# A change to a kernel

A Trainium2 kernel in raw Bass. Each change is traced through the code before it is run; then its result is given, and at the end why.

## The inputs

From the reference program:

~~~python
kernel_name = 'mk_decoder_postln_d1_seqx_r4_3c2bed'
~~~

The reference program's inputs, by name, type and shape:

~~~text
x: float32 [1, 2048, 256]
ctx_1024: float32 [1, 1601, 256]
L0_attn_W_in: float32 [256, 256]
L0_attn_b_in: float32 [256]
L0_attn_log_A: float32 [16, 16]
L0_attn_B_p: float32 [16, 16]
L0_attn_C_p: float32 [16, 16]
L0_attn_W_out: float32 [256, 256]
L0_attn_b_out: float32 [256]
L0_attn_gamma: float32 [256]
L0_attn_beta: float32 [256]
L0_xattn_Wq: float32 [256, 512]
L0_xattn_Wk: float32 [256, 512]
L0_xattn_Wv: float32 [256, 512]
L0_xattn_Wo: float32 [512, 256]
L0_xattn_bo: float32 [256]
L0_ffn_router_w: float32 [16, 256]
L0_ffn_gate_up_proj: float32 [16, 256, 512]
L0_ffn_down_proj: float32 [16, 256, 256]
L0_ffn_shared_gate_w: float32 [1024, 256]
L0_ffn_shared_up_w: float32 [1024, 256]
L0_ffn_shared_down_w: float32 [256, 1024]
~~~

## The kernel

This version passes the check below. Parts that the changes do not touch are left out, as marked.

~~~python
from contextlib import ExitStack
import concourse.bass as bass
from concourse import mybir
F32 = mybir.dt.float32
F32R = mybir.dt.float32r
I32 = mybir.dt.int32
ALU = mybir.AluOpType
ACT = mybir.ActivationFunctionType
AX = mybir.AxisListType
P = 128
S, D = 2048, 256
TILES = S // P
DK = D // P
KEYS = 1601
KEYS_PAD = 1602
KT = (KEYS + P - 1) // P
LAST = KEYS - (KT - 1) * P
HEADS, DH = 8, 64
HID = HEADS * DH
PAIRS = HEADS // 2
QC = 512
CHUNKS = S // QC
QT = QC // P
EPS = 1e-5
TILE_U = 2 * QT
KC = [(0, 402), (402, 400), (802, 400), (1202, 400)]
def before_attention(nc, io, mem):
    K1, K2, V, ident = mem["K1"], mem["K2"], mem["V"], mem["ident"]
    with ExitStack() as ctx:
        def sb(name, shape, dt=F32):
            return ctx.enter_context(nc.sbuf_tensor(name, shape, dt))
        def sem(name):
            return ctx.enter_context(nc.semaphore(name))
        xT = sb("xT", [P, DK, S])
        z = xT[:, :, :].rearrange("p k (a n) -> p (k a) n", n=D)
        state = sb("state", [P, DK, S])
        xring = sb("xring", [P, 2, 4, D])
        w_in = sb("w_in", [P, DK, D])
        w_out = sb("w_out", [P, DK, D])
        ctxT = sb("ctxT", [P, DK, KEYS_PAD])
        wk = sb("wk", [P, DK, HID])
        wv = sb("wv", [P, DK, HID])
        cols = sb("cols", [P, 4, DK])
        rows = mem["x1"]
        decay = sb("decay", [P, 3, DK])
        bB = sb("bB", [P, DK])
        stats = sb("stats", [P, 4, 2, 6])
        mv = sb("mv", [P, 2, TILES, 2])
        ve = sb("ve", [P, 2, TILES])
        rstd = sb("rstd", [P, 2, TILES])
        mhalf = sb("mhalf", [P, 4])
        shift = sb("shift", [P, TILES])
        wq0 = sb("wq0", [P, DK, P])
        x1Tb = w_in[:, :, :].rearrange("p k (a n) -> p a k n", n=P)
        x1T, Q1, mxp, nm = mem["x1T"], mem["Q1"][0], mem["mxp"], mem["nm"]
        banks = [ctx.enter_context(nc.psum_tensor(f"bank_a{i}", [P, 512], F32)) for i in range(8)]
        d_x = [sem(f"d_xT{c}") for c in range(4)]
        d_win, d_rows = sem("d_win"), sem("d_rows")
        d_ident = sem("d_ident")
        d_ctx, d_wv = sem("d_ctx"), sem("d_wv")
        d_xring = [sem(f"d_xring{i}") for i in range(2)]
        d_dup0 = sem("d_dup0")
        d_dup = mem["d_dup"]
        d_x1 = sem("d_x1")
        d_x1T = [sem(f"d_x1T{i}") for i in range(2)]
        prep = sem("prep")
        a_exp = sem("a_exp")
        p_in, a_u, v_scan = sem("p_in"), sem("a_u"), sem("v_scan")
        p_out, v_z = sem("p_out"), sem("v_z")
        v_link = sem("v_link")
        v_mv1, v_mv2 = sem("v_mv1"), sem("v_mv2")
        g_const, g_link, g_xb, g_rstd1, g_rstd2 = sem("g_const"), sem("g_link"), sem("g_xb"), sem("g_rstd1"), sem("g_rstd2")
        v_b = sem("v_b")
        p_k, a_khi, v_klo = sem("p_k"), sem("a_khi"), sem("v_klo")
        p_v, a_v = sem("p_v"), sem("a_v")
        p_t, a_t = sem("p_t"), sem("a_t")
        g_x1b = sem("g_x1b")
        v_shift2, a_x1 = sem("v_shift2"), sem("a_x1")
        p_q0, a_q0, v_q0 = sem("p_q0"), sem("a_q0"), sem("v_q0")
        p_mx0, v_mx0, v_nm0 = sem("p_mx0"), sem("v_mx0"), sem("v_nm0")
        G = TILES // 4
        kunits = [(p, j) for p in range(PAIRS) for j in range(len(KC))]
        kv = ([("k", n) for n in range(4)] + [("v", n) for n in range(8)] + [("k", n) for n in range(4, 8)]
              + [u for n in range(4) for u in (("k", 8 + 2 * n), ("k", 9 + 2 * n), ("v", 8 + n))]
              + [("v", n) for n in range(12, KT)])
        PIECES = TILE_U * len(KC)
        THREE_FROM = 22
        def slots(out=None, key=None, val=None, norm_b=None, shifts=None, norm_c=None, tr=None, query=None, piece=None,
                  low=None):
            def do(f, n, end):
                if f and 0 <= n < end:
                    f(n)
            pieces = iter(range(PIECES))
            for t in range(len(kv) + 4):
                do(out, t, TILES)
                do(norm_b, t - 5, TILES)
                if t % 4 == 1:
                    do(shifts, (t - 9) // 4, G)
                do(norm_c, t - 10, TILES)
                do(tr, t - 12, TILES)
                if t == 16:
                    do(query, 0, 1)
                if t > 16:
                    do(piece, next(pieces, -1), PIECES)
                if t < len(kv):
                    kind, u = kv[t]
                    do(key if kind == "k" else val, u, 16)
                if t > 16:
                    do(piece, next(pieces, -1), PIECES)
                if t < len(kv) and kv[t][0] == "k":
                    do(low, kv[t][1], 16)
                if t >= THREE_FROM:
                    do(piece, next(pieces, -1), PIECES)
        block = ctx.enter_context(nc.Block())
        @block.sync
        def _(sp):
            sp.dma_start(w_in[:], io["w_inT"].rearrange("(k p) n -> p k n", p=P)).then_inc(d_win, 16)
            sp.dma_start(cols[:], io["cols"]).then_inc(d_win, 16)
            for c in range(4):
                sp.dma_start(xT[:, :, c * 512:(c + 1) * 512],
                             io["xT"].rearrange("(k p) n -> p k n", p=P)[:, :, c * 512:(c + 1) * 512]).then_inc(d_x[c], 16)
            sp.dma_start(w_out[:], io["w_outT"].rearrange("(k p) n -> p k n", p=P)).then_inc(d_rows, 16)
            for i, n in enumerate(("b_out", "gamma", "beta", "bo")):
                sp.dma_start(rows[:, i, :], io[n].partition_broadcast(P)).then_inc(d_rows, 16)
            sp.dma_start(wk[:], io["wk"].rearrange("(k p) n -> p k n", p=P)).then_inc(d_ctx, 16)
            sp.dma_start(ctxT[:], io["ctxT"].rearrange("(k p) n -> p k n", p=P)).then_inc(d_ctx, 16)
            def load_x(g):
                sp.dma_start(xring[:, g % 2], io["x"].rearrange("(t p) n -> p t n", p=P)[:, 4 * g:4 * g + 4, :]
                             ).then_inc(d_xring[g % 2], 16)
            load_x(0)
            sp.dma_start(wv[:], io["wv"].rearrange("(k p) n -> p k n", p=P)).then_inc(d_wv, 16)
            load_x(1)
            sp.dma_start(ident[:], io["ident"]).then_inc(d_ident, 16)
            sp.dma_start(wq0[:], io["wq"].rearrange("(k p) n -> p k n", p=P)[:, :, 0:P]).then_inc(d_ident, 16)
            def repeat_keys(p):
                sp.wait_ge(a_khi, 2 * len(KC) * (p + 1))
                for h in (2 * p, 2 * p + 1):
                    sp.dma_start(K1[DH:P, h, :].bitcast(F32), K1[0:DH, h, :].bitcast(F32)
                                 ).then_inc(d_dup if p else d_dup0, 16)
            def store_x1b(g):
                sp.wait_ge(g_x1b, g + 1)
                sp.dma_start(io["x1b"].rearrange("(t p) n -> p t n", p=P)[:, 4 * g:4 * g + 4, :],
                             z[:, 4 * g:4 * g + 4, :]).then_inc(d_x1, 16)
            repeat_keys(0)
            for g in (2, 3):
                sp.wait_ge(v_b, 4 * (g - 1))
                load_x(g)
            store_x1b(0)
            repeat_keys(1)
            store_x1b(1)
            repeat_keys(2)
            store_x1b(2)
            store_x1b(3)
            repeat_keys(3)
            sp.wait_ge(d_x1, 16 * G)
        @block.gpsimd
        def _(pool):
            pool.memset(mhalf[:], -0.5).then_inc(g_const, 1)
            pool.wait_ge(g_const, 1)
            pool.memset(K2[DH:DH + 1, :, :].bitcast(F32), 1.0).then_inc(g_const, 1)
            pool.wait_ge(g_const, 2)
            pool.wait_ge(d_rows, 80)
            links = [0]
            def link(ins):
                links[0] += 1
                ins.then_inc(g_link, 1)
                pool.wait_ge(g_link, links[0])
            def xb(g):
                pool.wait_ge(d_xring[g % 2], 16 * (g // 2 + 1))
                for t in range(4):
                    ins = pool.tensor_tensor(xring[:, g % 2, t], xring[:, g % 2, t], rows[:, 2, :], ALU.add)
                    ins.then_inc(g_xb, 1)
            def inverse(n, g, ready, done):
                pool.wait_ge(ready, 4 * (g + 1))
                link(pool.tensor_scalar(ve[:, n, 4 * g:4 * g + 4], mv[:, n, 4 * g:4 * g + 4, 1], EPS, None, ALU.add))
                pool.tensor_tensor(rstd[:, n, 4 * g:4 * g + 4], ve[:, n, 4 * g:4 * g + 4], mhalf[:], ALU.pow
                                   ).then_inc(done, 1)
            def x1b(g):
                pool.wait_ge(p_t, 4 * (g + 1))
                pool.wait_ge(a_x1, 4 * (g + 1))
                for t in range(4 * g, 4 * g + 4):
                    ins = pool.tensor_tensor(z[:, t, :], z[:, t, :], rows[:, 3, :], ALU.add)
                ins.then_inc(g_x1b, 1)
            def first(g):
                inverse(0, g, v_mv1, g_rstd1)
            def second(g):
                inverse(1, g, v_mv2, g_rstd2)
# ... lines 188 to 191 left out
        def _(act):
# ... lines 193 to 195 left out
            for n in range(8):
                c, e = n // 2, n % 2
                act.wait_ge(p_in, n + 1)
                act.activation(state[:, e, c * 512:(c + 1) * 512], banks[n % 2][:], ACT.Identity,
                               bias=bB[:, e:e + 1], scale=cols[:, 2, e:e + 1]).then_inc(a_u, 1)
            def key_high(n):
                p, j = kunits[n]
                k0, kn = KC[j]
                act.wait_ge(p_k, n + 1)
                for h in range(2):
                    act.activation(K1[0:DH, 2 * p + h, k0:k0 + kn], banks[4 + n % 2][DH * h:DH * h + DH, 0:kn],
                                   ACT.Copy).then_inc(a_khi, 1)
            def value(n):
                rows_n = P if n < KT - 1 else LAST
                act.wait_ge(p_v, n + 1)
                act.activation(V[0:rows_n, n, :], banks[6 + n % 2][0:rows_n, :], ACT.Copy).then_inc(a_v, 1)
            def transposed(t):
                act.wait_ge(p_t, t + 1)
                if t < QT:
                    act.activation(x1T[:, :, t * P:(t + 1) * P], banks[t % 2][:, 0:D].rearrange("p (k n) -> p k n", k=DK),
                                   ACT.Copy).then_inc(a_t, 1)
                    return
                if t >= QT + 2:
                    act.wait_ge(d_x1T[t % 2], 16 * ((t - QT) // 2))
                act.activation(x1Tb[:, t % 2], banks[t % 2][:, 0:D].rearrange("p (k n) -> p k n", k=DK),
                               ACT.Copy).then_inc(a_t, 1)
                act.wait_ge(a_t, t + 1)
                act.dma_start(io["x1T"].rearrange("(k p) n -> p k n", p=P)[:, :, t * P:(t + 1) * P],
                              x1Tb[:, t % 2]).then_inc(d_x1T[t % 2], 16)
            def norm_c(t):
                if t % 4 == 0:
                    act.wait_ge(v_shift2, t // 4 + 1)
                act.activation(z[:, t], z[:, t], ACT.Identity, bias=shift[:, t:t + 1], scale=rstd[:, 1, t:t + 1]
                               ).then_inc(a_x1, 1)
            def query_high(_):
                act.wait_ge(p_q0, 1)
                for h in range(2):
                    act.activation(Q1[0:DH, h], banks[2][DH * h:DH * h + DH, :], ACT.Copy).then_inc(a_q0, 1)
            slots(key=key_high, val=value, norm_c=norm_c, tr=transposed, query=query_high)
            act.wait_ge(d_x1T[0], 16 * (TILES - QT) // 2)
            act.wait_ge(d_x1T[1], 16 * (TILES - QT) // 2)
        @block.vector
        def _(dve):
            links = [0]
            def link(ins):
                links[0] += 1
                ins.then_inc(v_link, 1)
                dve.wait_ge(v_link, links[0])
# ... lines 244 to 262 left out
            def key_low(n):
                p, j = kunits[n]
                k0, kn = KC[j]
                dve.wait_ge(a_khi, 2 * (n + 1))
                for h in range(2):
                    dve.tensor_tensor(K2[0:DH, 2 * p + h, k0:k0 + kn], banks[4 + n % 2][DH * h:DH * h + DH, 0:kn],
                                      K1[0:DH, 2 * p + h, k0:k0 + kn].bitcast(F32), ALU.subtract).then_inc(v_klo, 1)
            def norm_a(t):
                if t == 0:
                    dve.wait_ge(d_rows, 80)
                dve.wait_ge(p_out, t + 1)
                dve.tensor_tensor(z[:, t], banks[2 + t % 2][:, 0:D], rows[:, 0, :], ALU.add).then_inc(v_z, 1)
                dve.wait_ge(v_z, t + 1)
                link(dve.bn_stats(stats[:, t % 4, 0, :], z[:, t]))
                dve.bn_aggr(mv[:, 0, t], stats[:, t % 4, 0, :]).then_inc(v_mv1, 1)
# ... lines 278 to 287 left out
            def shifts(g):
                dve.wait_ge(g_rstd2, g + 1)
                tiles = slice(4 * g, 4 * g + 4)
                dve.scalar_tensor_tensor(shift[:, tiles], mv[:, 1, tiles, 0], -1.0, rstd[:, 1, tiles], ALU.mult, ALU.mult
                                         ).then_inc(v_shift2, 1)
            def query_low(_):
                for h in range(2):
                    dve.wait_ge(a_q0, h + 1)
                    dve.tensor_tensor(Q1[DH:P, h], banks[2][DH * h:DH * h + DH, :], Q1[0:DH, h].bitcast(F32), ALU.subtract
                                      ).then_inc(v_q0, 1)
            def piece_maximum(n):
                dve.wait_ge(p_mx0, n + 1)
                u, j = n // len(KC), n % len(KC)
                dve.tensor_reduce(mxp[:, 0, u, j:j + 1], banks[2 + (n + 1) % 2][:, 0:KC[j][1]], AX.X, ALU.max
                                  ).then_inc(v_mx0, 1)
            slots(out=norm_a, low=key_low, norm_b=norm_b, shifts=shifts, query=query_low, piece=piece_maximum)
            dve.wait_ge(v_mx0, PIECES)
            dve.tensor_reduce(nm[:, 0], mxp[:, 0], AX.X, ALU.max, negate=True).then_inc(v_nm0, 1)
            dve.wait_ge(v_nm0, 1)
        @block.tensor
        def _(pe):
            for n in range(8):
# ... lines 310 to 315 left out
                for k in range(DK):
                    mm = pe.matmul(banks[n % 2][:], w_in[:, k, e * P:(e + 1) * P], xT[:, k, c * 512:(c + 1) * 512],
                                   start=(k == 0), stop=(k == DK - 1))
                mm.then_inc(p_in, 1)
            pe.wait_ge(prep, 5)
            pe.wait_ge(a_u, 8)
            def out_proj(t):
                pe.wait_ge(v_scan, 2 * (t // 4 + 1))
                if t >= 2:
                    pe.wait_ge(v_z, t - 1)
                for k in range(DK):
                    mm = pe.matmul(banks[2 + t % 2][:, 0:D], state[:, k, t * P:(t + 1) * P], w_out[:, k, :],
                                   start=(k == 0), stop=(k == DK - 1))
                mm.then_inc(p_out, 1)
            def key(n):
                p, j = kunits[n]
                k0, kn = KC[j]
                if n == 0:
                    pe.wait_ge(d_ctx, 32)
                if n >= 2:
                    pe.wait_ge(v_klo, 2 * (n - 1))
                for k in range(DK):
                    mm = pe.matmul(banks[4 + n % 2][:, 0:kn], wk[:, k, p * P:(p + 1) * P], ctxT[:, k, k0:k0 + kn],
                                   start=(k == 0), stop=(k == DK - 1))
                mm.then_inc(p_k, 1)
            def val(n):
                rows_n = P if n < KT - 1 else LAST
                if n == 0:
                    pe.wait_ge(d_wv, 16)
                if n >= 2:
                    pe.wait_ge(a_v, n - 1)
                for k in range(DK):
                    mm = pe.matmul(banks[6 + n % 2][0:rows_n, :], ctxT[:, k, n * P:n * P + rows_n], wv[:, k, :],
                                   start=(k == 0), stop=(k == DK - 1))
                mm.then_inc(p_v, 1)
            def transpose(t):
                if t == 0:
                    pe.wait_ge(d_ident, 32)
                pe.wait_ge(a_x1, t + 1)
                if t >= 2:
                    pe.wait_ge(a_t, t - 1)
                for k in range(DK):
                    mm = pe.transpose(banks[t % 2][:, k * P:(k + 1) * P], z[:, t, k * P:(k + 1) * P], ident[:])
                mm.then_inc(p_t, 1)
            def query(_):
                pe.wait_ge(a_t, QT)
                pe.wait_ge(v_z, TILES)
                for k in range(DK):
                    mm = pe.matmul(banks[2][:], wq0[:, k, :], x1T[:, k, :], start=(k == 0), stop=(k == DK - 1))
                mm.then_inc(p_q0, 1)
            def piece(n):
                u, j = n // len(KC), n % len(KC)
                h, i = u // QT, u % QT
                k0, kn = KC[j]
                if n == 0:
                    pe.wait_ge(v_q0, 2)
                    pe.wait_ge(d_dup0, 32)
                if n >= 2:
                    pe.wait_ge(v_mx0, n - 1)
                pe.matmul(banks[2 + (n + 1) % 2][:, 0:kn], Q1[:, h, i * P:(i + 1) * P], K1[:, h, k0:k0 + kn],
                          start=True, stop=True).then_inc(p_mx0, 1)
            slots(out=out_proj, key=key, val=val, tr=transpose, query=query, piece=piece)
STEP_MX = 1 + 2 * QT * len(KC)
CHUNK_MISC = 2 * PAIRS + 2
G_ADDS = KT - 1
DIVS = 8
LAST_V = (3, 5, 7, 9, 11, 12)
SEED = 1
DIVIDE_AFTER = (2, 4, 6, 9, 12, 15, 18, 21)
OUTPUT_AT = (9, 11)
RESIDUAL_AFTER = [3 * (t - 1) for t in OUTPUT_AT]
RING = 4
def attention(nc, io, mem):
    K1, K2, V, ident = mem["K1"], mem["K2"], mem["V"], mem["ident"]
    x1T, mxp, nm = mem["x1T"], mem["mxp"], mem["nm"]
    with ExitStack() as ctx:
        def sb(name, shape, dt=F32):
            return ctx.enter_context(nc.sbuf_tensor(name, shape, dt))
        def sem(name):
            return ctx.enter_context(nc.semaphore(name))
        wq = sb("wq", [P, DK, HID])
        wo = sb("wo", [P, PAIRS, D])
        x1 = mem["x1"]
        Q1 = [mem["Q1"][0], sb("Q1b", [P, 2, QC], F32R)]
        Q2 = sb("Q2", [P, 2, 2, QC], F32R)
        probs = sb("probs", [P, RING, 2 * QC])
        accG = sb("accG", [P, 2 * QC])
        accL = sb("accL", [P, 2 * QC])
        ones = sb("ones", [P, DH])
        o_raw = sb("o_raw", [P, QC])
        rsum = sb("rsum", [P, QC])
        oT = sb("oT", [P, PAIRS, QC])
        mrow = sb("mrow", [2 * QT, 2, P], F32R)
        st6 = sb("st6", [P, QT, 6])
        mv3 = sb("mv3", [P, QT, 2])
        ve3 = sb("ve3", [P, QT])
        rstd3 = sb("rstd3", [P, QT])
        eps3 = sb("eps3", [P, QT])
        mhalf3 = sb("mhalf3", [P, QT])
        st = [ctx.enter_context(nc.psum_tensor(f"st{i}", [P, 2 * QC], F32)) for i in range(2)]
        av = ctx.enter_context(nc.psum_tensor("av", [P, QC], F32))
        misc = ctx.enter_context(nc.psum_tensor("misc", [P, QC], F32))
        mx = [ctx.enter_context(nc.psum_tensor(f"mx{i}", [P, QC], F32)) for i in range(2)]
        d_wq = sem("d_wq")
        d_wo, d_x1Tc, d_x1c, d_x2 = sem("d_wo"), sem("d_x1Tc"), sem("d_x1c"), sem("d_x2")
        d_q2 = [sem(f"d_q2_{i}") for i in range(2)]
        d_m = [sem(f"d_m_{i}") for i in range(2)]
        p_q, a_hi, v_lo = sem("p_q"), sem("a_hi"), sem("v_lo")
        p_mx, v_mx, v_nm, p_mT, v_mT = sem("p_mx"), sem("v_mx"), sem("v_nm"), sem("p_mT"), sem("v_mT")
        p_qk = sem("p_qk")
        a_probs = sem("a_probs")
        p_pv = sem("p_pv")
        v_add, g_add = sem("v_add"), sem("g_add")
        a_av, p_sum, v_misc, v_o = sem("a_av"), sem("p_sum"), sem("v_misc"), sem("v_o")
        p_wo, v_r, v_mv3, g_rs3, v_x2 = sem("p_wo"), sem("v_r"), sem("v_mv3"), sem("g_rs3"), sem("v_x2")
        v_rsum = sem("v_rsum")
        v_stats = sem("v_stats")
        s_free = sem("s_free")
        v_link3, g_link3, g_ones = sem("v_link3"), sem("g_link3"), sem("g_ones")
        def rows_of(t):
            return P if t < KT - 1 else LAST
        def max_use(c, p):
            return c * CHUNK_MISC + (2 * p + 2 if p else 0)
        def sum_use(c, p):
            return c * CHUNK_MISC + (2 * p + 5 if p < PAIRS - 1 else CHUNK_MISC + 1)
        def out_use(c, a):
            return (c + 1) * CHUNK_MISC + 2 + a
        LAST_SUM_USE = CHUNKS * CHUNK_MISC
        def parity(p):
            return (p + 1) % 2
        block = ctx.enter_context(nc.Block())
        @block.sync
        def _(sp):
            def queries(F, par, n):
                sp.wait_ge(a_hi, (F + 1) * 2)
                sp.sem_inc(s_free, 1)
                if n:
                    sp.wait_ge(p_qk, SEED + (F - 1) * KT)
                sp.sem_inc(s_free, 1)
                sp.dma_start(Q2[0:DH, par].bitcast(F32), Q1[par][0:DH].bitcast(F32)).then_inc(d_q2[par], 16)
            def maxima(F, par):
                sp.wait_ge(v_mT, F + 1)
                sp.sem_inc(s_free, 1)
                for h in range(2):
                    sp.dma_start(Q2[DH:DH + 1, par, h, :].bitcast(F32), mrow[QT * h:QT * h + QT, par, :].bitcast(F32)
                                 ).then_inc(d_m[par], 16)
            def store(c):
                sp.wait_ge(v_x2, (c + 1) * QT)
                sp.sem_inc(s_free, 1)
                sp.dma_start(io["x2"].rearrange("(t p) n -> p t n", p=P)[:, bass.ds(c * QT, QT), :], x1[:]).then_inc(d_x2, 16)
                sp.sem_inc(s_free, 1)
            def chunk(c, first, last):
                for p in range(PAIRS):
                    F = c * PAIRS + (p + 1)
                    maxima(c * PAIRS + p, p % 2)
                    if not (last and p == PAIRS - 1):
                        queries(F, parity(p), True)
                    if p == PAIRS - 2 and not last:
                        sp.wait_ge(p_q, (c + 1) * PAIRS)
                        sp.sem_inc(s_free, 1)
                        sp.sem_inc(s_free, 1)
                        sp.dma_start(x1T[:], io["x1T"].rearrange("(k p) n -> p k n", p=P)[:, :, bass.ds((c + 1) * QC, QC)]
                                     ).then_inc(d_x1Tc, 16)
                    if p == 1 and not first:
                        store(c - 1)
                        sp.wait_ge(d_x2, c * 16)
                        sp.sem_inc(s_free, 1)
                        sp.dma_start(x1[:], io["x1b"].rearrange("(t p) n -> p t n", p=P)[:, bass.ds(c * QT, QT), :]
                                     ).then_inc(d_x1c, 16)
            queries(0, 0, False)
            sp.dma_start(wq[:], io["wq"].rearrange("(k p) n -> p k n", p=P)).then_inc(d_wq, 16)
            sp.dma_start(wo[:], io["wo"].rearrange("(k p) n -> p k n", p=P)).then_inc(d_wo, 16)
            sp.dma_start(x1[:], io["x1b"].rearrange("(t p) n -> p t n", p=P)[:, 0:QT, :]).then_inc(d_x1c, 16)
            chunk(0, True, False)
            with sp.Fori(1, CHUNKS - 1) as c:
                chunk(c, False, False)
            chunk(CHUNKS - 1, False, True)
            sp.wait_ge(p_qk, SEED + (CHUNKS * PAIRS - 1) * KT)
            for c in range(CHUNKS - 1):
                sp.dma_start(mem["x2"][:, c * QT:(c + 1) * QT], io["x2"].rearrange("(t p) n -> p t n", p=P)[:, c * QT:(c + 1) * QT, :]
                             ).then_inc(mem["d_x2i"][c], 16)
            for i, name in enumerate(("s_gateT", "s_upT")):
                sp.dma_start(mem["uncut"][:, i], io[name].rearrange("(k p) n -> p k n", p=P)).then_inc(mem["d_gu"], 16)
        @block.gpsimd
        def _(pool):
            pool.sem_inc(g_add, G_ADDS)
            pool.memset(ones[:], 1.0).then_inc(g_ones, 1)
            pool.wait_ge(g_ones, 1)
            pool.memset(mhalf3[:], -0.5).then_inc(g_ones, 1)
            pool.wait_ge(g_ones, 2)
            pool.memset(eps3[:], EPS).then_inc(g_ones, 1)
            pool.wait_ge(g_ones, 3)
            def inverse(c):
                pool.wait_ge(v_mv3, (c + 1) * QT)
                pool.tensor_tensor(ve3[:], mv3[:, :, 1], eps3[:], ALU.add).then_inc(g_link3, 1)
                pool.wait_ge(g_link3, c + 1)
                pool.tensor_tensor(rstd3[:], ve3[:], mhalf3[:], ALU.pow).then_inc(g_rs3, 1)
                pool.wait_ge(g_rs3, c + 1)
            def chunk(c, first, last):
                for p in range(PAIRS):
                    shared = LAST_V if last and p == PAIRS - 1 else ()
                    for n, t in enumerate(t for t in range(1, KT) if t not in shared):
                        if p == 0 and t == KT - 1 and not first:
                            inverse(c - 1)
                        r = rows_of(t)
                        pool.wait_ge(a_probs, (c * PAIRS + p) * KT + (2 + t + 1))
                        if n == 0:
                            pool.wait_ge(p_sum, SEED + c * PAIRS + p)
                            so_far = probs[:, (p * KT) % RING]
                        else:
                            so_far = accG
                            pool.wait_ge(g_add, (c * PAIRS + p) * G_ADDS + (G_ADDS + n))
                        pool.tensor_tensor(accG[0:r], so_far[0:r], probs[0:r, (p * KT + t) % RING], ALU.add).then_inc(g_add, 1)
            chunk(0, True, False)
# ... lines 530 to 533 left out
        def _(act):
            act.sem_inc(a_probs, 2)
            act.sem_inc(a_av, SEED)
            def q_high(F, par, h, n):
                act.wait_ge(p_q, F + 1)
                if n and h == 0:
                    act.wait_ge(p_qk, SEED + (F - 1) * KT)
                act.activation(Q1[par][0:DH, h], mx[par][DH * h:DH * h + DH, :], ACT.Copy).then_inc(a_hi, 1)
# ... lines 542 to 558 left out
            def copy_av(c, p):
                act.wait_ge(p_pv, (c * PAIRS + (p + 1)) * KT + RING)
                act.wait_ge(v_o, SEED + (c * PAIRS + p) * DIVS)
                act.activation(o_raw[:], av[:], ACT.Copy).then_inc(a_av, 1)
            def chunk(c, first, last):
                for p in range(PAIRS):
                    ahead = not (last and p == PAIRS - 1)
                    F = c * PAIRS + (p + 1)
                    if ahead:
                        q_high(F, parity(p), 0, True)
                        q_high(F, parity(p), 1, True)
                    if p > 0:
                        copy_av(c, p - 1)
                    elif not first:
                        copy_av(c - 1, PAIRS - 1)
                    for t in range(KT):
                        exp(c, p, t)
# ... lines 576 to 582 left out
        def _(dve):
            def q_low(F, par):
                for h in range(2):
                    dve.wait_ge(a_hi, F * 2 + (h + 1))
                    ins = dve.tensor_tensor(Q1[par][DH:P, h], mx[par][DH * h:DH * h + DH, :],
                                            Q1[par][0:DH, h].bitcast(F32), ALU.subtract).then_inc(v_lo, 1)
                dve.wait_ge(v_lo, F * 2 + 2)
                dve.sem_inc(v_mx, 1)
            def piece_maxima(F, par, between):
                for u in range(2 * QT):
                    for j, (k0, kn) in enumerate(KC):
                        n = len(KC) * u + j + 1
                        dve.wait_ge(p_mx, F * (STEP_MX - 1) + n)
                        dve.tensor_reduce(mxp[:, par, u, j:j + 1], mx[(par + n) % 2][:, 0:kn], AX.X, ALU.max
                                          ).then_inc(v_mx, 1)
                        if n in between:
                            between[n]()
                dve.wait_ge(v_mx, F * STEP_MX + STEP_MX)
                dve.tensor_reduce(nm[:, par], mxp[:, par], AX.X, ALU.max, negate=True).then_inc(v_nm, 1)
            def max_row(F, par):
                dve.wait_ge(p_mT, F + 1)
                dve.tensor_copy(mrow[:, par], misc[0:2 * QT, 0:P]).then_inc(v_mT, 1)
                dve.wait_ge(v_mT, F + 1)
                dve.sem_inc(v_misc, 1)
# ... lines 607 to 635 left out
            def norm(c):
                dve.wait_ge(g_rs3, c + 1)
                for i in range(QT):
                    dve.tensor_scalar(x1[:, i], x1[:, i], mv3[:, i, 0:1], rstd3[:, i:i + 1], ALU.subtract, ALU.mult
                                      ).then_inc(v_x2, 1)
            def chunk(c, first, last):
                for p in range(PAIRS):
                    ahead = not (last and p == PAIRS - 1)
                    F = c * PAIRS + (p + 1)
                    between = {}
                    if p or not first:
                        before = (c, p - 1) if p else (c - 1, PAIRS - 1)
                        for i, n in enumerate(DIVIDE_AFTER):
                            between[n] = lambda i=i: divide(*before, i)
                    if p == 1 and not first:
                        between[1] = lambda: norm(c - 1)
                    if p == 0 and not first:
                        for i, n in enumerate(RESIDUAL_AFTER):
                            between[n] = lambda i=i: (residual(c - 1, 2 * i, misc), residual(c - 1, 2 * i + 1, misc))
                    max_row(c * PAIRS + p, p % 2)
                    if p == 0 and first:
                        dve.sem_inc(v_misc, 3)
                    if ahead:
                        q_low(F, parity(p))
                        piece_maxima(F, parity(p), between)
                    else:
                        for n in sorted(between):
                            between[n]()
                        for n, t in enumerate(LAST_V):
                            r = rows_of(t)
                            dve.wait_ge(a_probs, (c * PAIRS + p) * KT + (2 + t + 1))
                            place = probs[0:r, (p * KT + t) % RING]
                            if n == 0:
                                dve.tensor_copy(accL[:], place).then_inc(v_add, 1)
                            else:
                                dve.wait_ge(v_add, n)
                                dve.tensor_tensor(accL[0:r], accL[0:r], place, ALU.add).then_inc(v_add, 1)
# ... lines 673 to 686 left out
        def _(pe):
# ... lines 688 to 692 left out
            def q_proj(pair, par):
                for k in range(DK):
                    mm = pe.matmul(mx[par][:], wq[:, k, pair * P:(pair + 1) * P], x1T[:, k, :],
                                   start=(k == 0), stop=(k == DK - 1))
                mm.then_inc(p_q, 1)
# ... lines 698 to 706 left out
            def max_transpose(c, p):
                pe.wait_ge(v_nm, c * PAIRS + (p + 1))
                pe.wait_ge(v_misc, SEED + max_use(c, p))
                pe.transpose(misc[0:2 * QT, 0:P], nm[:, p % 2], ident[:]).then_inc(p_mT, 1)
            def scores_1(c, p, t):
                g, r = p * KT + t, rows_of(t)
                pe.wait_ge(a_probs, c * PAIRS * KT + (g + 1))
                for h in range(2):
                    pe.matmul(st[g % 2][0:r, h * QC:(h + 1) * QC], K1[:, 2 * p + h, t * P:t * P + r], Q1[p % 2][:, h],
                              start=True, stop=False)
# ... lines 717 to 746 left out
                    for h in range(2):
                        mm = pe.matmul(misc[h * DH:(h + 1) * DH, :], ones[:], acc[:, h * QC:(h + 1) * QC],
                                       start=acc is parts[0], stop=acc is parts[-1])
                mm.then_inc(p_sum, 1)
            def output(c, a):
                pe.wait_ge(d_wo, 16)
                pe.wait_ge(v_misc, SEED + out_use(c, a))
                pe.wait_ge(v_o, SEED + (c * PAIRS + PAIRS) * DIVS)
                for i in (2 * a, 2 * a + 1):
                    for p in range(PAIRS):
                        mm = pe.matmul(misc[:, (i % 2) * D:(i % 2 + 1) * D], oT[:, p, i * P:(i + 1) * P], wo[:, p, :],
                                       start=(p == 0), stop=(p == PAIRS - 1))
                    mm.then_inc(p_wo, 1)
            def last_output(end):
                steps = CHUNKS * PAIRS
                if not end:
                    pe.wait_ge(v_o, SEED + (steps - 1) * DIVS)
                    pe.wait_ge(v_mx, steps * STEP_MX)
                for i in range(QT):
                    if end:
                        pe.wait_ge(v_o, SEED + (steps - 1) * DIVS + (i + 1) * DIVS // QT)
                    for p in ((PAIRS - 1,) if end else range(PAIRS - 1)):
                        mm = pe.matmul(mx[i // 2][:, (i % 2) * D:(i % 2 + 1) * D], oT[:, p, i * P:(i + 1) * P], wo[:, p, :],
                                       start=(p == 0 and i % 2 == 0), stop=end, skip_group_check=True)
                    if end:
                        mm.then_inc(p_wo, 1)
            def chunk(c, first, last):
                for p in range(PAIRS):
                    ahead = not (last and p == PAIRS - 1)
                    F, pair, par = c * PAIRS + (p + 1), (p + 1) % PAIRS, parity(p)
                    before = (c, p - 1) if p else None if first else (c - 1, PAIRS - 1)
                    use = F * STEP_MX
                    done = [0]
                    def next_piece():
                        done[0] += 1
                        if ahead and done[0] < STEP_MX:
                            max_scores(F, pair, par, use, done[0])
                    scores_1(c, p, 0)
                    max_transpose(c, p)
                    scores_1(c, p, 1)
                    if ahead:
                        pe.wait_ge(v_mx, use - 1)
                        if first and p == 0:
                            pe.wait_ge(d_wq, 16)
                            pe.wait_ge(mem["d_dup"], (HEADS - 2) * 16)
                        if pair == 0:
                            pe.wait_ge(d_x1Tc, (c + 1) * 16)
                        q_proj(pair, par)
                    if before:
                        values(*before, KT - 1)
                    scores_2(c, p, 0)
                    scores_2(c, p, 1)
                    if before:
                        sums(*before, sum_use(*before))
                    values(c, p, 0)
                    for t in range(2, KT):
                        scores_1(c, p, t)
                        next_piece()
                        scores_2(c, p, t)
                        next_piece()
                        values(c, p, t - 1)
                        next_piece()
                        if p == 0 and not first and t in OUTPUT_AT:
                            output(c - 1, OUTPUT_AT.index(t))
            pe.wait_ge(g_ones, 1)
            chunk(0, True, False)
            with pe.Fori(1, CHUNKS - 1) as c:
                chunk(c, False, False)
            chunk(CHUNKS - 1, False, True)
            values(CHUNKS - 1, PAIRS - 1, KT - 1)
            last_output(False)
            sums(CHUNKS - 1, PAIRS - 1, LAST_SUM_USE, shared=True)
            last_output(True)
EXPERTS, FE = 16, 256
SF = 1024
FK = SF // P
ETILES = TILES + EXPERTS - 1
GRID_REV, GRID_THR, GRID_J, GRID_ID = 0, EXPERTS, EXPERTS + TILES, EXPERTS + TILES + ETILES
GRID = GRID_ID + TILES
ROW = D + 1
ZT = 4
def route_and_share(nc, io, mem):
    x2, pos, te, ident = mem["x2"], mem["pos"], mem["te"], mem["ident"]
    w_gate_up, w_down = mem["w_gate_up"], mem["w_down"]
    with ExitStack() as ctx:
        def sb(name, shape, dt=F32):
            return ctx.enter_context(nc.sbuf_tensor(name, shape, dt))
        def sem(name):
            return ctx.enter_context(nc.semaphore(name))
# ... lines 836 to 848 left out
        top = sb("top", [P, TILES])
# ... lines 850 to 865 left out
        bt = [ctx.enter_context(nc.psum_tensor(f"bt{i}", [P, 512], F32)) for i in range(2)]
        bg = [ctx.enter_context(nc.psum_tensor(f"bg{i}", [P, 512], F32)) for i in range(2)]
        bu = [ctx.enter_context(nc.psum_tensor(f"bu{i}", [P, 512], F32)) for i in range(2)]
        br = ctx.enter_context(nc.psum_tensor("br", [P, 512], F32))
        bp = ctx.enter_context(nc.psum_tensor("bp", [P, 512], F32))
# ... lines 871 to 882 left out
        LOGITS_AT = {0: 0, 2: 1, 4: 2, 6: 3}
        lgT = work[0:EXPERTS, :, :, :].rearrange("p a t n -> p (a t n)")
        def bank_of(t):
            return (bt[0], bt[1], br, bp)[t] if t < QT else bt[t % 2]
        def tiles_at(f):
            return [t for t in (QT + 2 * f, QT + 2 * f + 1) if t < TILES]
# ... lines 889 to 901 left out
            def load_gate_up(e):
                sp.dma_start(w_gate_up[:, e * DK:(e + 4) * DK, :],
                             io["gate_up"].rearrange("e (k p) n -> p (e k) n", p=P)[:, e * DK:(e + 4) * DK, :]
                             ).then_inc(mem["d_experts"], 16)
# ... lines 906 to 959 left out
            def cut_high(f):
                act.wait_ge(d_gu, 32)
                for n in range(2):
                    act.activation(wgu[n][0][:, :, f * P:(f + 1) * P], uncut[n][:, :, f * P:(f + 1) * P], ACT.Copy
                                   ).then_inc(a_whi, 1)
            def copy_transposed(tiles):
                for t in tiles:
                    act.wait_ge(p_tr, t + 1)
                    act.activation(x2T[0][:, :, t * P:(t + 1) * P], bank_of(t)[:, 0:D].rearrange("p (k n) -> p k n", k=DK),
                                   ACT.Copy).then_inc(a_tr, 1)
# ... lines 970 to 995 left out
            def step(ins):
                n_route[0] += 1
                ins.then_inc(v_route, 1)
                dve.wait_ge(v_route, n_route[0])
            def by_tile(ap):
                return ap.unsqueeze(2).to_broadcast([P, TILES, EXPERTS])
            def by_expert(ap, n=TILES):
                return ap.unsqueeze(1).to_broadcast([P, n, EXPERTS])
# ... lines 1004 to 1017 left out
            def count():
                dve.wait_ge(p_px, 1)
                dve.wait_ge(g_zero, 4)
                for t in range(TILES):
                    step(dve.tensor_tensor(carry[:, t + 1], bp[:, 256 + t * EXPERTS:256 + (t + 1) * EXPERTS], carry[:, t],
                                           ALU.add))
# ... lines 1024 to 1037 left out
            def experts():
                tiles = grid[:, GRID_J:GRID_J + ETILES].unsqueeze(2).to_broadcast([P, ETILES, EXPERTS])
                step(dve.tensor_tensor(cmpj[:], by_expert(incl[:], ETILES), tiles, ALU.is_le))
                step(dve.tensor_reduce(tef[:, 0], cmpj[:], AX.X, ALU.add))
                step(dve.tensor_scalar(tef[:, 1], tef[:, 0], float(EXPERTS - 1), None, ALU.min))
                step(dve.tensor_copy(te[:], tef[:, 1]))
            def hidden(c, f):
                dve.wait_ge(a_silu, c * FK + (f + 1))
                dve.tensor_tensor(hT[:, f], hT[:, f], bu[f % 2][:], ALU.mult).then_inc(v_h, 1)
# ... lines 1047 to 1053 left out
            def x_low(tiles):
                for t in tiles:
                    dve.wait_ge(a_tr, t + 1)
                    tile = slice(t * P, (t + 1) * P)
                    dve.tensor_tensor(x2T[1][:, :, tile], bank_of(t)[:, 0:D].rearrange("p (k n) -> p k n", k=DK),
                                      x2T[0][:, :, tile].bitcast(F32), ALU.subtract).then_inc(v_xlo, 1)
            def w_low(f):
                for n in range(2):
                    cols = slice(f * P, (f + 1) * P)
                    dve.wait_ge(a_whi, 2 * f + n + 1)
                    dve.tensor_tensor(wgu[n][1][:, :, cols], uncut[n][:, :, cols], wgu[n][0][:, :, cols].bitcast(F32),
                                      ALU.subtract).then_inc(v_wlo, 1)
# ... lines 1066 to 1175 left out
UNROLL = 6
TURNS = (ETILES - 1) // UNROLL
def experts(nc, io, mem):
    base, pos, te, ident = mem["x2"], mem["pos"], mem["te"], mem["ident"]
    w_gate_up, w_down = mem["w_gate_up"], mem["w_down"]
    with ExitStack() as ctx:
        def sb(name, shape, dt=F32):
            return ctx.enter_context(nc.sbuf_tensor(name, shape, dt))
        def sem(name):
            return ctx.enter_context(nc.semaphore(name))
# ... lines 1186 to 1201 left out
        bx = [ctx.enter_context(nc.psum_tensor(f"bx{i}", [P, 512], F32)) for i in range(2)]
        bgu = [ctx.enter_context(nc.psum_tensor(f"bgu{i}", [P, 512], F32)) for i in range(2)]
        bh = [ctx.enter_context(nc.psum_tensor(f"bh{i}", [P, 512], F32)) for i in range(2)]
        by = [ctx.enter_context(nc.psum_tensor(f"by{i}", [P, 512], F32)) for i in range(2)]
# ... lines 1206 to 1219 left out
            def load(j, r):
                sp.dma_start(xs[:, r], xs_rows[:, bass.ds(j, 1), :].squeeze(1)).then_inc(d_xs[r], 16)
# ... lines 1222 to 1264 left out
            def inverse(g):
                pool.wait_ge(v_mv4, 4 * (g + 1))
                pool.tensor_tensor(ve4[:, 4 * g:4 * g + 4], mv4[:, 4 * g:4 * g + 4, 1], eps4[:], ALU.add).then_inc(g_l4, 1)
                pool.wait_ge(g_l4, g + 1)
                pool.tensor_tensor(rstd4[:, 4 * g:4 * g + 4], ve4[:, 4 * g:4 * g + 4], mhalf4[:], ALU.pow).then_inc(g_r4, 1)
# ... lines 1270 to 1273 left out
            def copy_x(j, r):
                act.wait_ge(p_x, j + 1)
                act.activation(xsT[:, r], bx[r % 2][:, 0:D], ACT.Copy).then_inc(a_x, 1)
            def gate(j, r):
                act.wait_ge(p_e, j + 1)
                act.activation(sil[:, r], bgu[r % 2][:, 0:FE], ACT.Silu).then_inc(a_s, 1)
# ... lines 1280 to 1297 left out
            def product(j, r):
                dve.wait_ge(a_s, j + 1)
                dve.tensor_tensor(h[:, r], sil[:, r], bgu[r % 2][:, FE:2 * FE], ALU.mult).then_inc(v_hh, 1)
            def copy_h(j, r):
                dve.wait_ge(p_h, j + 1)
                dve.tensor_copy(hTt[:, r], bh[r % 2][:, 0:FE]).then_inc(v_hT, 1)
            def copy_y(j, r, stored):
                dve.wait_ge(p_y, j + 1)
                if stored is not None:
                    dve.wait_ge(d_y[r], stored)
                dve.tensor_copy(row[:, r:r + 1], xs[:, r, D:D + 1]).then_inc(v_row, 1)
                dve.tensor_copy(ysb[:, r], by[r % 2][:, 0:D]).then_inc(v_y, 1)
# ... lines 1310 to 1343 left out
            def expert_of(j):
                return pe.value_load(te[0:1, bass.ds(j, 1)], min_val=0, max_val=EXPERTS - 1)
# ... lines 1346 to 1352 left out
            def gate_up(j, r, e):
                pe.wait_ge(a_x, j + 1)
                for k in range(DK):
                    mm = pe.matmul(bgu[r % 2][:], xsT[:, r, k * P:(k + 1) * P],
                                   w_gate_up[:, bass.ds(e * DK + k, 1), :].squeeze(1), start=(k == 0), stop=(k == DK - 1))
                mm.then_inc(p_e, 1)
# ... lines 1359 to 1371 left out
                    mm = pe.matmul(by[r % 2][:, 0:D], hTt[:, r, k * P:(k + 1) * P],
                                   w_down[:, bass.ds(e * DK + k, 1), :].squeeze(1), start=(k == 0), stop=(k == DK - 1))
                mm.then_inc(p_y, 1)
            def slot(j, n, i):
                r0, r1, r2 = n, (n + 1) % UNROLL, (n + 2) % UNROLL
                e = expert_of(j)
                if not (isinstance(j, int) and j == ETILES - 1):
                    transpose_x(j + 1, r2, (i + 1 + (n + 2) // UNROLL) * 16)
                transpose_h(j - 1, r0)
                gate_up(j, r1, e)
                down(j - 1, r0)
            transpose_x(0, 0, 16)
            transpose_x(1, 1, 16)
            pe.wait_ge(mem["d_experts"], 16 * (EXPERTS // 4 + 2))
            gate_up(0, 0, expert_of(0))
            for n in range(UNROLL):
                slot(1 + n, n, 0)
            with pe.Fori(1, TURNS - 1) as i:
                for n in range(UNROLL):
                    slot(i * UNROLL + (1 + n), n, i)
            for j in range((TURNS - 1) * UNROLL + 1, ETILES):
                slot(j, (j - 1) % UNROLL, (j - 1) // UNROLL)
            transpose_h(ETILES - 1, (ETILES - 1) % UNROLL)
            down(ETILES - 1, (ETILES - 1) % UNROLL)
def program(nc, io, stages=3):
    with ExitStack() as outer:
        def sb(name, shape, dt=F32):
            return outer.enter_context(nc.sbuf_tensor(name, shape, dt))
        def next_address():
            return (nc.sbuf_base + 31) // 32 * 32
        mem = {"ident": sb("ident", [P, P]),
               "x1": sb("x1", [P, QT, D])}
        start = next_address()
        mem["x2"] = nc.alloc_sbuf_tensor_at("x2", [P, TILES, D], F32, offset=start)
        mem["uncut"] = nc.alloc_sbuf_tensor_at("uncut", [P, 2, DK, SF], F32, offset=start + 4 * TILES * D)
        mem["d_dup"] = outer.enter_context(nc.semaphore("d_dup"))
        mem["d_x2i"] = [outer.enter_context(nc.semaphore(f"d_x2i{c}")) for c in range(CHUNKS - 1)]
        mem["d_gu"] = outer.enter_context(nc.semaphore("d_gu"))
        mem["d_xs"] = [outer.enter_context(nc.semaphore(f"d_xs{i}")) for i in range(UNROLL)]
        mem["d_experts"] = outer.enter_context(nc.semaphore("d_experts"))
        with ExitStack() as ctx:
            for name, shape, dt in (("K1", [P, HEADS, KEYS_PAD], F32R), ("K2", [P, HEADS, KEYS_PAD], F32R),
                                    ("V", [P, KT, HID], F32),
                                    ("x1T", [P, DK, QC], F32),
                                    ("mxp", [P, 2, TILE_U, len(KC)], F32),
                                    ("nm", [P, 2, TILE_U], F32)):
                mem[name] = ctx.enter_context(nc.sbuf_tensor(name, shape, dt))
            mem["Q1"] = [ctx.enter_context(nc.sbuf_tensor("Q1a", [P, 2, QC], F32R))]
            before_attention(nc, io, mem)
            if stages > 1:
                attention(nc, io, mem)
        if stages > 2:
            sb("x2_place", [P, TILES, D])
            mem["w_gate_up"] = sb("w_gate_up", [P, EXPERTS * DK, 2 * FE])
            w_down_at = next_address()
            mem["w_down"] = sb("w_down", [P, EXPERTS * DK, D])
            mem["pos"] = sb("pos", [P, TILES], mybir.dt.uint32)
            mem["te"] = sb("te", [P, ETILES], I32)
            mem["x2T_low"] = nc.alloc_sbuf_tensor_at("x2T_low", [P, DK, S], F32R, offset=w_down_at + 4 * EXPERTS * D)
            mem["xs"] = nc.alloc_sbuf_tensor_at("xs", [P, UNROLL, ROW], F32, offset=next_address())
            route_and_share(nc, io, mem)
            experts(nc, io, mem)
_SCRATCH = {"x1b": (S, D), "x1T": (D, S), "x2": (S, D), "sorted_x": (ETILES * P, ROW), "routed": (S + 1, D)}
def kernel(x, ctx_1024, L0_attn_W_in, L0_attn_b_in, L0_attn_log_A, L0_attn_B_p, L0_attn_C_p, L0_attn_W_out,
           L0_attn_b_out, L0_attn_gamma, L0_attn_beta, L0_xattn_Wq, L0_xattn_Wk, L0_xattn_Wv, L0_xattn_Wo,
           L0_xattn_bo, L0_ffn_router_w, L0_ffn_gate_up_proj, L0_ffn_down_proj, L0_ffn_shared_gate_w,
           L0_ffn_shared_up_w, L0_ffn_shared_down_w):
    import numpy as np
    import concourse.bacc as bacc
    from concourse.bass_utils import run_bass_kernel_spmd
    ctx_rows = ctx_1024[0]
    host = {
        "x": x[0], "xT": x[0].T, "ctxT": np.concatenate([ctx_rows, ctx_rows[-1:]]).T,
        "w_inT": L0_attn_W_in.T, "w_outT": L0_attn_W_out.T,
        "cols": np.stack([np.reshape(a, (DK, P)) for a in (L0_attn_b_in, L0_attn_log_A, L0_attn_B_p, L0_attn_C_p)]
                         ).transpose(2, 0, 1),
        "b_out": L0_attn_b_out, "gamma": L0_attn_gamma, "beta": L0_attn_beta, "bo": L0_xattn_bo,
        "wq": L0_xattn_Wq, "wk": L0_xattn_Wk, "wv": L0_xattn_Wv, "wo": L0_xattn_Wo,
        "routerT": L0_ffn_router_w.T, "gate_up": L0_ffn_gate_up_proj, "down": L0_ffn_down_proj,
        "s_gateT": L0_ffn_shared_gate_w.T, "s_upT": L0_ffn_shared_up_w.T, "s_downT": L0_ffn_shared_down_w.T,
        "ident": np.eye(P, dtype=np.float32), "upper": np.triu(np.ones((P, P), np.float32), 1),
        "grid": np.concatenate([np.tile(np.concatenate([EXPERTS - np.arange(EXPERTS), P * np.arange(TILES), np.arange(ETILES)]
                                       ).astype(np.float32), (P, 1)),
                                (1 + np.arange(P)[:, None] + P * np.arange(TILES)[None, :]).astype(np.float32)], 1),
    }
    nc = bacc.Bacc("TRN2", target_bir_lowering=False, num_devices=1)
    io, arrays = {}, {}
    for name, a in host.items():
        a = np.ascontiguousarray(a)
        arrays["in_" + name] = a
        io[name] = nc.dram_tensor("in_" + name, a.shape, mybir.dt.from_np(a.dtype), kind="ExternalInput").ap()
    for name, shape in _SCRATCH.items():
        io[name] = nc.dram_tensor("scratch_" + name, shape, F32, kind="Internal").ap()
    io["out"] = nc.dram_tensor("out_0", (S, D), F32, kind="ExternalOutput").ap()
# ... lines 1466 to 1469 left out
~~~

## The check

Each version is built for the chip and then run in the instruction-level simulator with its race detector on. The run must end, and the outputs must be finite and agree with the reference within bounds. A version can fail by a data race, a semaphore race, a deadlock, NaN or inf, wrong values, a read of memory that it has not written, or a refusal by the build. The simulator fills memory that was never written with NaN and refuses most reads of bytes that still belong to an earlier tile. The race detector takes semaphore waits and drains, with what follows from them, as order. Queue order serves between TensorE's matmuls and transposes, except in the row-tile case below; on another engine it does not order a compute instruction's write after an earlier compute instruction's read, whatever the distance. It also counts as data races, when nothing orders them, two engines on one PSUM bank and 32-partition quadrant, reads included; two matmuls from different row tiles of one tiling mode into one bank and quadrant; and two Pool instructions in which different Q7 cores both read or both write the same 16 partitions, the cores being counted from each operand's start partition. A wait on an engine's compute instruction covers its earlier compute instructions. Most reads of SBUF or PSUM bytes last written under another tensor's name are refused, padding included.

## Change 1, to the kernel above

~~~diff
--- before.py
+++ after.py
@@ -50,7 +50,6 @@
         rstd = sb("rstd", [P, 2, TILES])
         mhalf = sb("mhalf", [P, 4])
         shift = sb("shift", [P, TILES])
-        wq0 = sb("wq0", [P, DK, P])
         x1Tb = w_in[:, :, :].rearrange("p k (a n) -> p a k n", n=P)
         x1T, Q1, mxp, nm = mem["x1T"], mem["Q1"][0], mem["mxp"], mem["nm"]
         banks = [ctx.enter_context(nc.psum_tensor(f"bank_a{i}", [P, 512], F32)) for i in range(8)]
@@ -81,8 +80,7 @@
         G = TILES // 4
         kunits = [(p, j) for p in range(PAIRS) for j in range(len(KC))]
         kv = ([("k", n) for n in range(4)] + [("v", n) for n in range(8)] + [("k", n) for n in range(4, 8)]
-              + [u for n in range(4) for u in (("k", 8 + 2 * n), ("k", 9 + 2 * n), ("v", 8 + n))]
-              + [("v", n) for n in range(12, KT)])
+              + [u for n in range(8, KT) for u in (("k", n), ("v", n))] + [("k", n) for n in range(KT, 16)])
         PIECES = TILE_U * len(KC)
         THREE_FROM = 22
         def slots(out=None, key=None, val=None, norm_b=None, shifts=None, norm_c=None, tr=None, query=None, piece=None,
@@ -131,7 +129,7 @@
             sp.dma_start(wv[:], io["wv"].rearrange("(k p) n -> p k n", p=P)).then_inc(d_wv, 16)
             load_x(1)
             sp.dma_start(ident[:], io["ident"]).then_inc(d_ident, 16)
-            sp.dma_start(wq0[:], io["wq"].rearrange("(k p) n -> p k n", p=P)[:, :, 0:P]).then_inc(d_ident, 16)
+            sp.dma_start(mem["wq"][:], io["wq"].rearrange("(k p) n -> p k n", p=P)).then_inc(d_ident, 16)
             def repeat_keys(p):
                 sp.wait_ge(a_khi, 2 * len(KC) * (p + 1))
                 for h in (2 * p, 2 * p + 1):
@@ -361,7 +359,7 @@
                 pe.wait_ge(a_t, QT)
                 pe.wait_ge(v_z, TILES)
                 for k in range(DK):
-                    mm = pe.matmul(banks[2][:], wq0[:, k, :], x1T[:, k, :], start=(k == 0), stop=(k == DK - 1))
+                    mm = pe.matmul(banks[2][:], mem["wq"][:, k, 0:P], x1T[:, k, :], start=(k == 0), stop=(k == DK - 1))
                 mm.then_inc(p_q0, 1)
             def piece(n):
                 u, j = n // len(KC), n % len(KC)
@@ -387,13 +385,12 @@
 RING = 4
 def attention(nc, io, mem):
     K1, K2, V, ident = mem["K1"], mem["K2"], mem["V"], mem["ident"]
-    x1T, mxp, nm = mem["x1T"], mem["mxp"], mem["nm"]
+    x1T, mxp, nm, wq = mem["x1T"], mem["mxp"], mem["nm"], mem["wq"]
     with ExitStack() as ctx:
         def sb(name, shape, dt=F32):
             return ctx.enter_context(nc.sbuf_tensor(name, shape, dt))
         def sem(name):
             return ctx.enter_context(nc.semaphore(name))
-        wq = sb("wq", [P, DK, HID])
         wo = sb("wo", [P, PAIRS, D])
         x1 = mem["x1"]
         Q1 = [mem["Q1"][0], sb("Q1b", [P, 2, QC], F32R)]
@@ -416,7 +413,6 @@
         av = ctx.enter_context(nc.psum_tensor("av", [P, QC], F32))
         misc = ctx.enter_context(nc.psum_tensor("misc", [P, QC], F32))
         mx = [ctx.enter_context(nc.psum_tensor(f"mx{i}", [P, QC], F32)) for i in range(2)]
-        d_wq = sem("d_wq")
         d_wo, d_x1Tc, d_x1c, d_x2 = sem("d_wo"), sem("d_x1Tc"), sem("d_x1c"), sem("d_x2")
         d_q2 = [sem(f"d_q2_{i}") for i in range(2)]
         d_m = [sem(f"d_m_{i}") for i in range(2)]
@@ -483,7 +479,6 @@
                         sp.dma_start(x1[:], io["x1b"].rearrange("(t p) n -> p t n", p=P)[:, bass.ds(c * QT, QT), :]
                                      ).then_inc(d_x1c, 16)
             queries(0, 0, False)
-            sp.dma_start(wq[:], io["wq"].rearrange("(k p) n -> p k n", p=P)).then_inc(d_wq, 16)
             sp.dma_start(wo[:], io["wo"].rearrange("(k p) n -> p k n", p=P)).then_inc(d_wo, 16)
             sp.dma_start(x1[:], io["x1b"].rearrange("(t p) n -> p t n", p=P)[:, 0:QT, :]).then_inc(d_x1c, 16)
             chunk(0, True, False)
@@ -787,7 +782,6 @@
                     if ahead:
                         pe.wait_ge(v_mx, use - 1)
                         if first and p == 0:
-                            pe.wait_ge(d_wq, 16)
                             pe.wait_ge(mem["d_dup"], (HEADS - 2) * 16)
                         if pair == 0:
                             pe.wait_ge(d_x1Tc, (c + 1) * 16)
@@ -1412,6 +1406,7 @@
         with ExitStack() as ctx:
             for name, shape, dt in (("K1", [P, HEADS, KEYS_PAD], F32R), ("K2", [P, HEADS, KEYS_PAD], F32R),
                                     ("V", [P, KT, HID], F32),
+                                    ("wq", [P, DK, HID], F32),
                                     ("x1T", [P, DK, QC], F32),
                                     ("mxp", [P, 2, TILE_U, len(KC)], F32),
                                     ("nm", [P, 2, TILE_U], F32)):
~~~

### Trace

1. The hunks, in the diff's order.
- `before_attention`: `wq0` [P, DK, P] goes.
- `kv`: the last 13 key and value units are reordered.
- Sync queue: the `wq0` load becomes a full load of `mem["wq"]`, still incrementing `d_ident` by 16.
- PE `query`: the stationary operand becomes `mem["wq"][:, k, 0:P]`.
- `attention`: `wq` comes from `mem`, and its local allocation goes.
- `d_wq` goes, along with its DMA and the PE wait.
- `program`: `wq` [P, DK, HID] F32 is allocated between `V` and `x1T`, live through both phases.

2. Order list. KT = 13 and LAST = 65. The old list has 4+8+4+12+1 = 29 entries. The new list has 4+8+4, then k8,v8 … k12,v12 (10), then k13,k14,k15 (3), again 29. Every k 0..15 and v 0..12 appears once, in ascending order per kind. Slots 0..15 are unchanged. k8 is at slot 16, v8 at 17, k12 at 24, v12 at 25 and k15 at 28.

3. Can the new order lock up? ScalarE, VectorE and TensorE walk the same `slots` sequence. `key(n)` waits `v_klo >= 2*(n-1)`, which is `key_low(n-2)`: for k13 (slot 26) that is k11's low at slot 22, and for k15 (slot 28) it is k13's low at slot 26. `val(12)` waits `a_v >= 11`, met by value(10) at slot 21. `piece(n)` waits `v_mx0 >= n-1`, an earlier piece. Every one of these waits points backwards in the shared sequence. The sync queue's `repeat_keys(2)` waits `a_khi >= 24`, reached after k11 (slot 22), and `repeat_keys(3)` waits 32, reached after k15 (slot 28). Within the phase only `d_dup0` comes back to PE, and it depends on k0..k3 only. No cycle.

4. Do the pieces still fit? PIECES = 8*4 = 32. Slots 17..21 give 2 each (10), and slots 22..32 give 3 each. The last piece falls in slot 29. The list length is unchanged, so this closes.

5. Bank hand-over. Keys use banks 4 and 5. DVE's low read waits for both ACT reads (`2 * (n + 1)`), and PE's rewrite waits for the low. Values use banks 6 and 7 with `a_v`. Pieces use banks 2 and 3 and head rows of pair 0 only. No engine pair gains an unordered access to a bank by the reorder. Writes late in the phase are also covered: DVE's closing `wait_ge(v_nm0, 1)` follows key_low(15), and key_low(15) waited `a_khi >= 32`, which covers ACT's earlier value(12).

6. Is `wq` loaded before its first read? The DMA fills all of [P, 2, 512]. `transpose(0)` on PE has `pe.wait_ge(d_ident, 32)`, and 16 + 16 = 32 needs both transfers in full. `query` comes at slot 16, after transpose 0 at slot 12. `mem["wq"][:, k, 0:P]` is the old `[:, :, 0:P]` slice: 128 fp32 columns in SBUF, a legal stationary operand with unchanged values.

7. Does the removed `d_wq` wait leave `q_proj` uncovered? `q_proj` reads `wq` on the same PE queue that already waited for `d_ident` 32, and the bytes stay under the one name with no later writer. The first `q_proj` is covered. The duplicate-key wait `(HEADS - 2) * 16` = 96 remains. The sync-side load and its semaphore go together, so no printed wait is orphaned.

8. Aliasing. `x2` and `uncut` are placed at `start`, just past `ident` and `x1` (4608), and reach 4608 + 16384 + 16384 = 37376. `K1` is still the first entry at 4608 and is 51264 bytes long, so both stay inside `K1`. The new entry follows `V` and does not shift that.

9. Does the first phase still fit? `wq` now coexists with everything in `before_attention`: +4096 for `wq`, -1024 for `wq0`, a net +3072 bytes per partition. Outer: ident 512 + x1 4096 = 4608. Shared: K1 51264, K2 51264, V 26624, wq 4096, x1T 4096, mxp 256, nm 64, Q1a 4096, in all 141760. Running total 146368.

10. Local tensors of that phase: xT 16384, state 16384, xring 8192, w_in 2048, w_out 2048, ctxT 2*1602*4 = 12816, wk 4096, wv 4096. These make 66064. Small ones: cols 32, decay 24, bB 8, stats 192, mv 256, ve 128, rstd 128, mhalf 16, shift 64, in all 848. Local sum 66912. `x1Tb`, `z` and `rows` are views and cost nothing.

11. The total without any padding is 146368 + 66912 = 213280 bytes. The Trainium skill's SBUF size accounting gives 224 KiB active less 16 KiB descriptor scratch, so about 208 KiB usable, or 212992 bytes. The excess is 288 bytes, and rounding addresses to 32 (`next_address` rounds so) raises it to 352. The previous version stood at 210208 unpadded, 2784 bytes inside the limit, which agrees with its building. The printed `bacc.Bacc(...)` call passes no argument that shrinks the scratch.

12. Could a tensor of the sum be dead at that point? `nc.sbuf_tensor` is entered on one `ExitStack` that closes only at the function's end, and the shared stack encloses it. All are held together. The last entries, `mhalf` and `shift`, are the ones that cross the limit. The "about" in the skill's figure leaves a small doubt, since the margin is a few hundred bytes.

13. The attention phase for comparison: 146368 plus wo 4096, Q1b 4096, Q2 8192, probs 16384, accG and accL 8192, oT 8192, and about 5.6 KB of smaller tensors comes to about 201 KB. It fits, so only `before_attention` overflows.

14. Weighing: ordering, semaphore counts, operand legality and aliasing all close. The one fault is capacity, met at allocation before any instruction runs and on every schedule. The forecast is a build refusal for lack of SBUF space.

Verdict before the run: the build refuses it (chance of passing: 7 in 100).

### Result

The version was refused by the build.

~~~text
AssertionError: ran out of SBUF while allocating tensor mv (dt.float32[128, 2, 16, 2]); need 256B, have 96B (base=229248, top=229344)
  line 1461, in kernel: program(nc, io)
  line 1415, in program: before_attention(nc, io, mem)
  line 48, in before_attention: mv = sb("mv", [P, 2, TILES, 2])
  line 31, in sb: return ctx.enter_context(nc.sbuf_tensor(name, shape, dt))
~~~

## Trying a fix

Steps 9 to 12 found this capacity fault. Allocation stops at `mv`: 256B needed, 96B left between base 229248 and top 229344. With `ve`, `rstd`, `mhalf` and `shift`, 608 bytes remain, so 512 must be freed; the larger early `wq` set it off.

~~~diff
--- before.py
+++ after.py
@@ -36,5 +36,5 @@
         state = sb("state", [P, DK, S])
         xring = sb("xring", [P, 2, 4, D])
-        w_in = sb("w_in", [P, DK, D])
+        w_in = mem["wq"][:, :, 0:D]
         w_out = sb("w_out", [P, DK, D])
         ctxT = sb("ctxT", [P, DK, KEYS_PAD])
@@ -51,5 +51,5 @@
         mhalf = sb("mhalf", [P, 4])
         shift = sb("shift", [P, TILES])
-        x1Tb = w_in[:, :, :].rearrange("p k (a n) -> p a k n", n=P)
+        x1Tb = w_out[:, :, :].rearrange("p k (a n) -> p a k n", n=P)
         x1T, Q1, mxp, nm = mem["x1T"], mem["Q1"][0], mem["mxp"], mem["nm"]
         banks = [ctx.enter_context(nc.psum_tensor(f"bank_a{i}", [P, 512], F32)) for i in range(8)]
@@ -113,5 +113,5 @@
         @block.sync
         def _(sp):
-            sp.dma_start(w_in[:], io["w_inT"].rearrange("(k p) n -> p k n", p=P)).then_inc(d_win, 16)
+            sp.dma_start(w_in, io["w_inT"].rearrange("(k p) n -> p k n", p=P)).then_inc(d_win, 16)
             sp.dma_start(cols[:], io["cols"]).then_inc(d_win, 16)
             for c in range(4):
@@ -130,4 +130,5 @@
             load_x(1)
             sp.dma_start(ident[:], io["ident"]).then_inc(d_ident, 16)
+            sp.wait_ge(p_in, 8)
             sp.dma_start(mem["wq"][:], io["wq"].rearrange("(k p) n -> p k n", p=P)).then_inc(d_ident, 16)
             def repeat_keys(p):
~~~

Viewing `w_in` inside `wq` frees 2048 bytes, leaving 1536 after the small tensors. The new `p_in` wait puts the full load behind all eight input products. `x1Tb` moves to `w_out`, whose last read, `out_proj(15)`, precedes `transpose(4)` on PE, and `p_t` orders the ACT write behind both. The remaining risk is a left-out use of `w_in` or `w_out`, or of a wait on the sync queue; it looks small. Chance of passing: 90 in 100.

The patched version passed the check.

The run confirms that viewing `w_in` inside `wq`, with `x1Tb` in `w_out`, frees enough space and passes in the simulator; nothing was run on a chip. No run tested the added `pe`-to-sync wait on `p_in` or the `x1Tb` move alone. The patch cures the overflow and keeps the full early `wq`. It gives up the overlap of that load with the input products.

## Why change 1 failed

All tensors that live together must fit below the allocator's top. The lifetimes come from the `ExitStack` scopes in the code, the approximate limit from the SBUF page of the Trainium skill, and the exact one from the message. Before the change, `before_attention` held only the 1024-byte `wq0`; the full `wq` was allocated after that phase's stack had closed, which left 2560 bytes spare.

On a chip. The build refuses this version, so no program exists and nothing reaches a chip.

The trace in hindsight. The forecast was right, and steps 9 to 12 decided it. Step 11's "The excess is 288 bytes", raised "to 352", is false against the real room: the message implies 212832 usable bytes, not 212992, so the excess with rounding is 512. Its "2784 bytes inside the limit" is really 2560 with rounding. Step 12's "`mhalf` and `shift`, are the ones that cross the limit" is false: `mv` crosses first, and even under the limit of 212992 it would have been `ve`. The result settles the doubt over "about" 208 KiB. The patched version keeps the new `kv` order, so in the simulator steps 2 to 5 hold.

To carry over. When a tensor moves from one phase's stack to an enclosing one, add up in bytes, rounded to the allocator's step, every phase it now spans. Treat the skill page's "about 208 KiB" as approximate: the room here was 160 bytes below 212992.
